# A change to a kernel

A Trainium2 kernel in raw Bass. Each change is traced through the code before it is run; then its result is given, and at the end why.

## The inputs

From the reference program:

~~~python
kernel_name = 'mk_perceiver_d2_seqx_r2_5acb4f'
~~~

The reference program's inputs, by name, type and shape:

~~~text
x: float32 [32, 32, 512]
ctx_1024: float32 [32, 257, 512]
L0_xattn_Wq: float32 [512, 512]
L0_xattn_bq: float32 [512]
L0_xattn_Wk: float32 [512, 512]
L0_xattn_bk: float32 [512]
L0_xattn_Wv: float32 [512, 512]
L0_xattn_bv: float32 [512]
L0_xattn_Wo: float32 [512, 512]
L0_xattn_bo: float32 [512]
L0_attn_Wq: float32 [512, 512]
L0_attn_Wk: float32 [512, 512]
L0_attn_Wv: float32 [512, 512]
L0_attn_gate_w: float32 [512, 512]
L0_attn_gate_b: float32 [512]
L0_attn_p_w: float32 [512, 512]
L0_attn_p_b: float32 [512]
L0_attn_out_w: float32 [512, 512]
L0_attn_out_b: float32 [512]
L0_attn_clock_w: float32 [512, 16]
L0_attn_clock_b: float32 [16]
L0_attn_ln1_g: float32 [512]
L0_attn_ln1_b: float32 [512]
L0_attn_ln2_g: float32 [512]
L0_attn_ln2_b: float32 [512]
L0_attn_mlp_w1: float32 [512, 2048]
L0_attn_mlp_b1: float32 [2048]
L0_attn_mlp_w2: float32 [2048, 512]
L0_attn_mlp_b2: float32 [512]
L0_ffn_Wg: float32 [512, 2048]
L0_ffn_bg: float32 [2048]
L0_ffn_Wu: float32 [512, 2048]
L0_ffn_bu: float32 [2048]
L0_ffn_Wd: float32 [2048, 512]
L0_ffn_bd: float32 [512]
L0_ffn_Wq: float32 [512, 512]
L0_ffn_keys: float32 [4, 64, 2, 64]
L0_ffn_down_embed: float32 [2048, 512]
L0_ffn_up_embed: float32 [2048, 512]
L1_xattn_ln_g: float32 [512]
L1_xattn_ln_b: float32 [512]
L1_xattn_Wq: float32 [512, 1024]
L1_xattn_Wkv: float32 [512, 2048]
L1_xattn_Wm: float32 [512, 1024]
L1_xattn_Wo: float32 [1024, 512]
L1_xattn_bo: float32 [512]
L1_attn_A: float32 [128]
L1_attn_Wb: float32 [512, 128]
L1_attn_bb: float32 [128]
L1_attn_Wc: float32 [128, 512]
L1_attn_bc: float32 [512]
L1_attn_Wd: float32 [512, 512]
L1_attn_bd: float32 [512]
L1_attn_Wdelta: float32 [512, 128]
L1_attn_bdelta: float32 [128]
L1_ffn_fast_b: float32 [16, 16]
L1_ffn_w_fc: float32 [2048, 512]
L1_ffn_w_proj: float32 [512, 2048]
L1_ffn_u: float32 [2048, 16]
L1_ffn_v: float32 [16, 512]
L1_ffn_gate: float32 []
~~~

## The kernel

This version passes the check below. Parts that the changes do not touch are left out, as marked.

~~~python
import numpy as np
import concourse.bass as bass
from concourse import mybir
from contextlib import ExitStack
B, L, D = 32, 32, 512
N = B * L
M = 257
KT_ = D // 128
TT = N // 128
C2 = N // 512
F = 2048
NQ = F // 512
# ... lines 13 to 15 left out
INNER = HD1 * H1
# ... lines 17 to 20 left out
GROUPS = [(w, half) for w in ("dk", "dv", "dq") for half in range(2)]
EARLY = (0, 1, 2, 3, 5)
EPS = 1e-5
def constant_tables():
# ... lines 25 to 30 left out
    base = np.where(np.arange(32)[None, :] < 17, np.cos(ang), np.sin(ang))
# ... lines 32 to 58 left out
TABLE_AT, at = {}, 0
# ... lines 60 to 68 left out
COLUMN_AT, at = {}, 0
# ... lines 70 to 73 left out
def perceiver(nc, dram, out):
# ... lines 75 to 80 left out
    with ctx:
        def sb(name, shape, dt=f32):
            return ctx.enter_context(nc.sbuf_tensor(name, shape, dt))
        def sem(name):
            return ctx.enter_context(nc.semaphore(name))
        consts = sb("consts", [128, TABLE_COLS])
        cols = sb("cols", [128, COLUMN_COLS])
        def tab(name, rows=128):
            a, n = TABLE_AT[name]
            return consts[0:rows, a:a + n]
# ... lines 91 to 93 left out
        XT = sb("XT", [128, 4, N])
        small = sb("small", [128, 64])
        moments = sb("moments", [128, 96])
        scales = sb("scales", [128, 80])
        f32r = mybir.dt.float32r
        last_high, last_low = sb("last_high", [128, 4, 32], f32r), sb("last_low", [128, 4, 32], f32r)
        last_raw = tab("rot").rearrange("p (k b) -> p k b", k=4)
        PIECES = 8
        with ExitStack() as until_last:
            def shared(name, shape):
                return until_last.enter_context(nc.sbuf_tensor(name, shape, f32))
            Y = shared("Y", [128, 4, N])
            XN = shared("XN", [128, 4, N])
            H = shared("H", [128, 2, 4, N])
            arena = shared("arena", [128, 6, 4, 512])
            RN = 18048
            R = shared("R", [128, RN])
        def over(n):
            until_last.enter_context(nc.sbuf_tensor(f"skip{len(skips)}", [128, n], f32))
            skips.append(n)
        skips = []
        with ExitStack() as until_last:
            def part(name, shape):
                return until_last.enter_context(nc.sbuf_tensor(name, shape, f32r))
# ... lines 118 to 120 left out
            over(2 * 2048)
            piece_high = part("piece_high", [128, PIECES, 4, 128])
            piece_low = part("piece_low", [128, PIECES, 4, 128])
            xn_high, xn_low = part("xn_high", [128, 4, N]), part("xn_low", [128, 4, N])
        with ExitStack() as until_last:
            def shared_r(name, shape):
                return until_last.enter_context(nc.sbuf_tensor(name, shape, f32r))
            over(10240)
# ... lines 129 to 136 stand in the diff
            over(1192)
            cth = shared_r("cth", [128, 4, 2, 256])
        with ExitStack() as until_last:
            over(28672 + N)
            z2_parts = until_last.enter_context(nc.sbuf_tensor("z2_parts", [128, N], f32r))
            over(9280 - 2 * N)
            v_parts = until_last.enter_context(nc.sbuf_tensor("v_parts", [128, 2, 4, 16], f32r))
            over(9448 - 9408)
            tern_more = until_last.enter_context(nc.sbuf_tensor("tern_more", [128, 2, 4, 512], f32r))
# ... lines 146 to 151 stand in the diff
            over(4096)
            late_high = rounded_part("late_high", [128, 2, 4, 512])
# ... lines 154 to 156 left out
            over(4608)
            lq_low, lk_low = rounded_part("lq_low", [128, 4, N]), rounded_part("lk_low", [128, 4, N])
            first_high = rounded_part("first_high", [128, 2, 4, 512])
        with ExitStack() as until_last:
            def small_ints(name, shape):
                return until_last.enter_context(nc.sbuf_tensor(name, shape, mybir.dt.bfloat16))
            over(28672 + 10752)
            rank_eq, count_eq = small_ints("rank_eq", [128, 256, 8]), small_ints("count_eq", [128, 128, 8])
            iota8, rank8 = small_ints("iota8", [128, 64, 8]), small_ints("rank8", [128, 1, 8])
            keys8, counts8 = small_ints("keys8", [128, 2 * PH, 8]), small_ints("counts8", [128, PH, 8])
        rank_eq, count_eq, iota8, rank8, keys8, counts8 = (x[:, :, :] for x in (rank_eq, count_eq, iota8, rank8, keys8, counts8))
        Yh, Yl = sb("Yh", [128, 4, N], f32r), sb("Yl", [128, 4, N], f32r)
        Hh, Hl = sb("Hh", [128, 4, N], f32r), sb("Hl", [128, 4, N], f32r)
        tern_up, tern_down = sb("tern_up", [128, 2, 4, 512], f32r), sb("tern_down", [128, 16, 512], f32r)
        def region(spec, base=R, limit=RN):
            got, at = {}, 0
            for name, shape in spec:
                n = int(np.prod(shape))
                ap = base[:, at:at + n]
                if len(shape) == 2:
                    ap = ap.rearrange("p (a b) -> p a b", a=shape[0])
                elif len(shape) == 3:
                    ap = ap.rearrange("p (a b c) -> p a b c", a=shape[0], b=shape[1])
                got[name] = ap
                at += n
            assert at <= limit, (at, limit)
            return got
        banks = [ctx.enter_context(nc.psum_tensor(f"bank{i}", [128, 512], f32)) for i in range(8)]
        act_bank_full, act_bank_free = sem("act_bank_full"), sem("act_bank_free")
        dve_bank_full, dve_bank_free = sem("dve_bank_full"), sem("dve_bank_free")
        slot_full = [sem(f"slot_full{i}") for i in range(6)]
        spilled = [sem(f"spilled{i}") for i in range(2)]
# ... lines 189 to 194 stand in the diff
        in_small = sem("in_small")
        xn_tile = sem("xn_tile")
        a_std, a_var = sem("a_std"), sem("a_var")
        cx_ready, top_ready, topexp_ready = sem("cx_ready"), sem("top_ready"), sem("topexp_ready")
        w_ready, w_stored, m_loaded, mt_ready, m_zero = (sem("w_ready"), sem("w_stored"), sem("m_loaded"),
                                                         sem("mt_ready"), sem("m_zero"))
        n_var, n_std = sem("n_var"), sem("n_std")
        out_stored = sem("out_stored")
        S = {n: sem(n) for n in (
            "b_ckln", "b_clock", "b_gsp", "b_gcs", "b_gcp", "b_pdif", "b_pexp", "b_sq", "b_rn", "b_cos",
            "a_khi", "a_qhi", "a_whi", "a_wlo", "a_chi", "a_clo", "a_nm", "a_xn", "a_ahi", "a_ctx", "c_topin", "c_topexp", "c_p", "c_kb", "c_fac", "c_ee", "c_mul", "c_y", "c_wq",
            "w_high", "w_low", "x_high", "x_low", "h_high", "h_low",
            "d_self", "d_zero", "d_max", "d_ct", "d_chi", "d_clo", "d_whi", "d_wlo", "d_last",
            "d_lhi", "d_llo", "d_xhi", "d_xlo", "d_phi", "d_plo", "d_kv",
            "e_a", "e_sp", "e_cum", "e_exp", "e_hh", "e_wd", "e_wdb", "f_abs", "f_rs", "f_round", "f_tern",
            "f_vhi", "f_vlo", "f_yhi", "f_hi", "f_q", "f_lo", "f_zhi", "n_plain")}
        class Units:
            def __init__(self, banks):
                self.banks, self.at, self.n = banks, {}, 0
# ... lines 214 to 218 left out
        UA, UV = Units(banks[0:4]), Units(banks[4:8])
# ... lines 220 to 268 left out
        for g_, (w, half) in enumerate(GROUPS):
            plan((w, half), rows4(PROJ[w][0], 0, PROJ[w][1] + 512 * half), g_ % 2)
        for half in range(2):
            plan(("dw", half), rows4("L1_xattn_Wo", 512 * half), half)
        dp_used = {}
        piece_used = {}
        released = {}
        def W(name):
            return arena[:, slot_of[name], :, :]
# ... lines 278 to 288 left out
        NS = region([("st", (TT, 6)), ("mv", (TT, 2)), ("std", (1, TT)), ("std1", (1, TT)), ("ratio", (1, TT)), ("warm", (1, 1))],
                    base=moments, limit=96)
        RB = region([("v", (8, 16, 33)), ("ot", (4, N)), ("reset", (1, N)), ("ck", (1, N)), ("p", (4, 256)), ("p2", (1, N)),
                     ("out", (8, 128)), ("rg", (1, N)), ("cw", (4, 16)), ("t", (2, N)), ("pm", (1, 32)), ("lg", (1, N))])
        RC = region([("sim", (8, 512)), ("kb", (4, 128)), ("Tx", (8, PH, 32)), ("Ex", (8, PH, 32)), ("Ry", (8, PH, 64)),
# ... lines 294 to 297 left out
        RT = RC
        CWQ = XN[:, 2:4].rearrange("p a b -> p (a b)").rearrange("p (k n) -> p k n", k=4)
# ... lines 300 to 316 stand in the diff
        EE = [RC["sim"][:, 0:4].rearrange("p t n -> p (t n)"), RC["sim"][:, 4:8].rearrange("p t n -> p (t n)"),
              RC["s"].rearrange("p t n -> p (t n)")]
        ct = H[:, 0, 0:2, :].rearrange("p k (b m) -> p (k b m)", b=2).rearrange("p (k b m) -> p k b m", k=4, b=2)
        ct_first = arena[:, 3, :, :].rearrange("p k (b m) -> p k b m", b=2)
        def batch_keys(bb):
            keys = kts[bb // 2 % 2].rearrange("p o i m -> p o (i m)")
            return keys[:, :, 289 * (bb % 2):289 * (bb % 2) + 289]
# ... lines 324 to 330 stand in the diff
        RF = region([("z", (1, N)), ("z2", (1, N)), ("r", (4, 512))])
        vT = R[:, 9216:9280].rearrange("p (k n) -> p k n", k=4)
        u_raw, u_row, proj_row = R[:, 14568:16616], R[:, 16616:17128], R[:, 17128:17640]
        sum_in = [R[:, 14656:15168], arena[:, 2:4, :, :].rearrange("p s a b -> p (s a b)")[:, 3472:3984]]
        SCALE = region([("sums", (2, 16)), ("total", (1, 4)), ("s", (1, 20)), ("rs", (1, 20))], base=scales, limit=80)
# ... lines 336 to 367 left out
        def normed(eng, l, c):
            eng.wait_ge(act_bank_free, UA.at[("feat", l, c, 3)] + 1)
# ... lines 370 to 375 left out
        def tl(t):
            return slice(128 * t, 128 * t + 128)
        block = ctx.enter_context(nc.Block())
        @block.tensor
        def _(pe):
            stage = [0]
            mm = nc.tensor.matmul
# ... lines 383 to 387 left out
            def open_act(key):
                u = UA.new(key)
                if u >= 4:
                    pe.wait_ge(act_bank_free, u - 3)
                return UA.banks[u % 4]
            def open_dve(key):
                u = UV.new(key)
                if u >= 4:
                    pe.wait_ge(dve_bank_free, u - 3)
                return UV.banks[u % 4]
            def on_act(key):
                pe.wait_ge(act_bank_free, UA.at[key] + 1)
            def on_dve(key):
                pe.wait_ge(dve_bank_free, UV.at[key] + 1)
# ... lines 402 to 665 left out
            def split_linear(b, name, o, high, low, c, new=False):
                n = piece_no[(name, o)]
                pe.wait_ge(S["w_low"], n + 1)
                for k in range(4):
                    if new:
                        pe.wait_ge(S["x_low"], 4 * c + k + 1)
                    wh, wl = piece_high[:, n % PIECES, k, :], piece_low[:, n % PIECES, k, :]
# ... lines 673 to 728 left out
            def factors_in(n):
# ... lines 730 to 733 left out
                linear(b[:, :], W(("ce", j)), tl(t % 4), Y, ch(t // 4)).then_inc(act_bank_full, 1)
# ... lines 735 to 743 left out
            def factors_out(n):
# ... lines 745 to 756 left out
                else:
                    linear(b[:, :], W(("cf", j)), tl(t % 4), SJ[j % 3], ch(t // 4)).then_inc(dve_bank_full, 1)
# ... lines 759 to 780 left out
            def memory(pr, units):
                pe.wait_ge(S["d_clo"], pr + 1)
                for o in units:
                    b = open_dve(("mem", pr, o)) if o in (2, 3) else open_act(("mem", pr, o))
                    for k in range(4):
                        wh, wl = wmh[:, o // 4, k, tl(o % 4)], wml[:, o // 4, k, tl(o % 4)]
                        for n_, (w_, c_) in enumerate(((wh, cth), (wh, ctl), (wl, cth))):
                            last = mm(b[:, :].rearrange("p (a c) -> p a c", a=2), w_, c_[:, k, :, :],
                                      start=(k == 0 and n_ == 0), stop=(k == 3 and n_ == 2))
                    last.then_inc(dve_bank_full if o in (2, 3) else act_bank_full, 1)
            def last_memory():
                on_act(("mrow", 1))
                b = open_act("m256")
                for o in range(OT1):
                    last = nc.tensor.transpose(b[:, 32 * o:32 * o + 32], last_rows[0:32, tl(o)], tab("ident", 32)[:, 0:32])
# ... lines 796 to 801 stand in the diff
                        for o in range(4):
                            n = 4 * g_ + o
# ... lines 804 to 817 stand in the diff
                        b = open_dve(("vt", bb, blk, half))
                        for o in range(4):
                            last = nc.tensor.transpose(b[:, tl(o)], kts[bb // 2 % 2][:, 4 * half + o, bb % 2, 128 * blk:128 * blk + 128],
                                                       tab("ident"))
# ... lines 822 to 845 left out
                        last = nc.tensor.transpose(b[:, tl(g)], probs(bb, g, 128 * blk, 128), tab("ident"))
# ... lines 847 to 852 left out
            def weighted(bb):
# ... lines 854 to 856 left out
                def part(lhs, rhs, first, row, stop):
                    for g in range(4):
                        for c in range(4):
                            a = 128 * (4 * (g // 2) + c) + 64 * (g % 2)
                            last = mm(b[32 * c:32 * c + 32, 64 * g:64 * g + 64], lhs[:, 128 * g + 32 * c:128 * g + 32 * c + 32],
                                      rhs[:, a:a + 64], start=(first and g == 0), stop=stop, tile_position=(row, 32 * c),
                                      skip_group_check=True)
# ... lines 864 to 870 stand in the diff
            pe.wait_ge(S["d_wlo"], 2)
            memory(0, range(4, 7))
            features(3, 1)
            memory(0, range(7, 8))
            pe.wait_ge(S["d_llo"], 1)
            for h in range(2):
                b = open_act(("mrow", h))
# ... lines 878 to 891 left out
            for pr in range(PAIRS):
# ... lines 893 to 899 left out
                pe.wait_ge(S["d_self"], pr + 1)
# ... lines 901 to 903 left out
                if pr:
                    out_rows(pr - 1)
# ... lines 906 to 916 stand in the diff
                prob_blocks(b0)
                fill(4)
# ... lines 919 to 965 left out
            def ed_then(b, o, c):
                mm(b[:, :], RE["wc"][:, 0, tl(o)], RE["hh"][:, 0, ch(c)], start=False, stop=True).then_inc(dve_bank_full, 1)
# ... lines 968 to 991 left out
            def low_rank_mix(c):
                on_act(("z", c))
                b = open_act(("z2", c))
                mm(b[0:LR, :], FB, RF["z"][0:16, 0, ch(c)], start=True, stop=True).then_inc(act_bank_full, 1)
# ... lines 996 to 1051 left out
        def _(act):
            end_stage, step = common(act, act_step)
            fn = nc.scalar.activation
            def unit(key):
                u = UA.at[key]
                act.wait_ge(act_bank_full, u + 1)
                return UA.banks[u % 4]
            def copy_out(dst, src):
                fn(dst, src, ACT.Copy).then_inc(act_bank_free, 1)
# ... lines 1061 to 1229 left out
            def normed_high(c, k):
                act.wait_ge(act_bank_free, UA.at[("feat", 1, c, k)] + 1)
                fn(xn_high[:, k, ch(c)], XN[:, k, ch(c)], ACT.Copy).then_inc(S["x_high"], 1)
            def inputs(c):
                for k in range(4):
                    b = unit(("feat", 1, c, k))
                    fn(XN[:, k, ch(c)], b[:, :], ACT.Identity, scale=col(LNS[1]["g"], k), bias=col(LNS[1]["b"], k)
                       ).then_inc(act_bank_free, 1)
# ... lines 1238 to 1249 left out
            for j in range(NQ):
                for i, (o, c) in enumerate(b1_order(j)):
# ... lines 1252 to 1255 left out
                    fn(hid_raw[:, n % 2], b[:, :], ACT.Gelu, bias=col("L0_attn_mlp_b1", 4 * j + o)).then_inc(act_bank_free, 1)
                    act.wait_ge(act_bank_free, UA.at[("b1", j, o, c)] + 1)
                    fn(hid_high[:, o, ch(c)], hid_raw[:, n % 2], ACT.Copy).then_inc(S["h_high"], 1)
# ... lines 1259 to 1277 left out
            for c in range(C2):
                fn(y_high[:, :, ch(c)], Y[:, :, ch(c)], ACT.Copy).then_inc(S["x_high"], 1)
# ... lines 1280 to 1297 left out
            def hidden_high(u):
                j, o, c = u // 8, u // 2 % 4, u % 2
                vrow(("cu", j, o, c))
                fn(hid_high[:, o, ch(c)], RC["s"][:, u % 4, :], ACT.Copy).then_inc(S["h_high"], 1)
            for j in range(NQ):
                for o in range(4):
                    for c in range(C2):
# ... lines 1305 to 1310 left out
                        fn(RC["s"][:, u % 4, :], b[:, :], ACT.Silu, bias=col("L0_ffn_bg", 4 * j + o)
                           ).then_inc(act_bank_free, 1)
# ... lines 1313 to 1327 left out
            def hidden(j, t):
                b = unit(("ce", j, t))
                fn(SJ[j % 3][:, t % 4, ch(t // 4)], b[:, :], ACT.Silu).then_inc(act_bank_free, 1)
# ... lines 1331 to 1333 left out
            act.wait_ge(dve_bank_full, UV.at[("cd", 3, C2 - 1, 3)] + 1)
# ... lines 1335 to 1337 left out
            for n in range(4, TT * NQ):
# ... lines 1339 to 1343 left out
                elif j < NQ:
                    if j >= 3 and t == 0:
                        act.wait_ge(dve_bank_full, UV.at[("cf", j - 3, TT - 1)] + 1)
                    hidden(j, t)
            act.wait_ge(S["d_last"], 16)
            fn(last_high[:, :, :], last_raw, ACT.Copy).then_inc(S["d_lhi"], 1)
            act.wait_ge(dve_bank_full, UV.at[("cf", 1, TT - 1)] + 1)
            for h in range(2):
                act.wait_ge(slot_full[slot_of[("dm", h)]], 16 * load_no[("dm", h)])
                fn(wmh[:, h], W(("dm", h)), ACT.Copy).then_inc(S["d_whi"], 1)
# ... lines 1354 to 1356 left out
            fn(cth[:, :, :, :], ct_first, ACT.Copy).then_inc(S["d_chi"], 1)
            features(3, 0)
            end_stage()
            def split_high(pr):
                act.wait_ge(S["d_ct"], 32 * (pr + 1))
                act.wait_ge(act_bank_full, UA.at[("mem", pr - 1, OT1 - 1)] + 1)
                fn(cth[:, :, :, :], ct, ACT.Copy).then_inc(S["d_chi"], 1)
# ... lines 1364 to 1378 stand in the diff
                    b = unit(("sc", bb, g))
                    act.wait_ge(S["d_max"], 2 * bb + g // 2 + 1)
# ... lines 1381 to 1387 stand in the diff
                b = unit(("ot", pr))
                at_ = 64 * (pr % (CB // 2))
                copy_out(OUT1[:, :, at_:at_ + 64].rearrange("p o (i q) -> p i o q", i=2),
                         b[:, :].rearrange("p (i o q) -> p i o q", i=2, o=8))
            deviations(3, 1)
            fn(dx_high[:, :, ch(0)], XN[:, :, ch(0)], ACT.Copy).then_inc(S["d_xhi"], 1)
# ... lines 1394 to 1396 left out
            for c, more in ((1, (7,)),):
                features(3, c)
                normed(act, 3, c)
                fn(dx_high[:, :, ch(c)], XN[:, :, ch(c)], ACT.Copy).then_inc(S["d_xhi"], 1)
                memory(0, more)
            for h in range(2):
# ... lines 1403 to 1419 stand in the diff
            for pr in range(PAIRS):
                b0, b1 = 2 * pr, 2 * pr + 1
# ... lines 1422 to 1438 left out
            act.wait_ge(act_bank_free, UA.at[("lt", 4, 3)] + 1)
# ... lines 1440 to 1443 left out
            fn(small[:, 34:35], small[:, 33:34], ACT.Ln, bias=tab("one")).then_inc(S["e_a"], 1)
# ... lines 1445 to 1447 left out
            for c in range(C2):
# ... lines 1449 to 1451 left out
                fn(RE["z"][:, 0, ch(c)], b[:, :], ACT.Identity, bias=col("L1_attn_bdelta")).then_inc(act_bank_free, 1)
            act.wait_ge(act_bank_free, UA.at[("dl", C2 - 1)] + 1)
# ... lines 1454 to 1463 left out
            fn(v_parts[:, 0], vT, ACT.Copy).then_inc(S["f_vhi"], 1)
            for n in range(2, 4):
                ternary(n)
            def inputs(c):
                for k in range(4):
                    fn(Yh[:, k, ch(c)], unit(("feat", 5, c, k))[:, :], ACT.Copy).then_inc(S["f_yhi"], 1)
# ... lines 1470 to 1473 left out
            def low_rank_mix(c):
                fn(Z2[:, ch(c)], unit(("z2", c))[0:LR, :], ACT.Copy, scale=col("gate", 0, LR)).then_inc(S["f_zhi"], 1)
# ... lines 1476 to 1478 left out
            act.wait_ge(act_bank_free, UA.at[("z2", 0)] + 1)
            def f_up(j, c, outs=range(4)):
                if j:
                    act.wait_ge(dve_bank_full, UV.at[("fp", j - 1, c, 3)] + 1)
                for o in outs:
# ... lines 1484 to 1487 left out
                    fn(RF["r"][:, n % 4, :], b[:, :], ACT.Relu, scale=SCALE["s"][:, 0, 4 * j + o:4 * j + o + 1]
                       ).then_inc(act_bank_free, 1)
                    act.wait_ge(act_bank_free, UA.at[("ff", j, c, o)] + 1)
# ... lines 1491 to 1493 left out
            act.wait_ge(act_bank_free, UA.at[("feat", 5, 1, 3)] + 1)
# ... lines 1495 to 1497 left out
            act.wait_ge(act_bank_free, UA.at[("z2", 1)] + 1)
# ... lines 1499 to 1510 left out
        def _(dve):
            end_stage, step = common(dve, dve_step)
            v = nc.vector
            def unit(key):
                u = UV.at[key]
                dve.wait_ge(dve_bank_full, u + 1)
                return UV.banks[u % 4]
            def on_act(key):
                dve.wait_ge(act_bank_free, UA.at[key] + 1)
            def stored(key):
                dve.wait_ge(dve_bank_free, UV.at[key] + 1)
# ... lines 1522 to 1535 left out
            def standardise(l, c, between=None):
# ... lines 1537 to 1544 left out
                for t in range(4 * c, 4 * c + 4):
                    v.tensor_scalar(spec["z"](t), row_bank(l, t)[:, :], NS["mv"][:, t, 0:1],
                                    NS["std"][:, 0, t:t + 1], ALU.subtract, ALU.mult).then_inc(dve_bank_free if c else act_bank_free, 1)
# ... lines 1548 to 1886 left out
            def spread(j, t):
# ... lines 1888 to 1898 left out
                if n >= 2:
                    dve.wait_ge(dve_bank_full, UV.at[("pt", (n - 2) // TT, (n - 2) % TT)] + 1)
# ... lines 1901 to 1905 left out
            def weigh(j, t):
# ... lines 1907 to 1909 left out
                v.tensor_tensor(x, b[:, :].rearrange("p (e n) -> p e n", e=4), x, ALU.mult).then_inc(dve_bank_free, 1)
# ... lines 1911 to 1915 left out
            for j in range(NQ):
                for o in range(4):
                    for c in range(C2):
# ... lines 1919 to 1924 left out
                        v.scalar_tensor_tensor(RC["s"][:, u % 4, :], b[:, :], col("L0_ffn_bu", 4 * j + o), RC["s"][:, u % 4, :],
                                               ALU.add, ALU.mult).then_inc(dve_bank_free, 1)
# ... lines 1927 to 1949 left out
            def from_factors(n):
                j, t = n // TT, n % TT
                if n >= STEPS - 4:
                    b = unit(("cf", j, t))
                    v.tensor_tensor(XT[:, :, tl(t)], b[:, :].rearrange("p (o n) -> p o n", o=4), XT[:, :, tl(t)], ALU.add
                                    ).then_inc(dve_bank_free, 1)
                else:
                    add_to_stream(("cf", j, t), t % 4, t // 4)
            def memory_low(h):
                dve.wait_ge(S["d_whi"], h + 1)
                v.tensor_tensor(wml[:, h], W(("dm", h)), wmh[:, h].bitcast(f32), ALU.subtract).then_inc(S["d_wlo"], 1)
# ... lines 1961 to 1970 left out
            dve.wait_ge(S["d_lhi"], 1)
            v.tensor_tensor(last_low[:, :, :], last_raw, last_high[:, :, :].bitcast(f32), ALU.subtract).then_inc(S["d_llo"], 1)
# ... lines 1973 to 1978 left out
            v.tensor_tensor(ctl[:, :, :, :], ct_first, cth[:, :, :, :].bitcast(f32), ALU.subtract).then_inc(S["d_clo"], 1)
            end_stage()
            memory_low(1)
            def split_low(pr):
                dve.wait_ge(S["d_chi"], pr + 1)
                v.tensor_tensor(ctl[:, :, :, :], ct, cth[:, :, :, :].bitcast(f32), ALU.subtract
                                ).then_inc(S["d_clo"], 1)
# ... lines 1986 to 1993 stand in the diff
                        b = unit(("vt", bb, blk, half))
                        v.tensor_copy(RD["vt"][:, 2 * (bb % 2) + blk, 512 * half:512 * half + 512], b[:, :]).then_inc(dve_bank_free, 1)
            def maxima(bb):
                for half in range(2):
                    x = 16 + 4 * (bb % 2) + 2 * half
                    for par in range(2):
                        u = UA.at[("sc", bb, 2 * half + par)]
# ... lines 2001 to 2003 left out
                    v.tensor_scalar(small[:, x:x + 2], small[:, x:x + 2], -HD1 ** -0.5, None, ALU.mult).then_inc(S["d_max"], 1)
            def memory(pr):
# ... lines 2006 to 2012 stand in the diff
                v.tensor_tensor(RDx["aot"][:, i, :].rearrange("p (g d) -> p g d", g=4),
                                b[:, 0:256].rearrange("p (g d) -> p g d", g=4),
                                small[:, 24 + 4 * i:28 + 4 * i].unsqueeze(2).to_broadcast([128, 4, 64]), ALU.mult
                                ).then_inc(dve_bank_free, 1)
            def output(cc):
                for o in range(4):
                    x = XT[:, o, cs(cc)]
                    v.scalar_tensor_tensor(x, unit(("dw", cc, o))[:, 0:CT], col("L1_xattn_bo", o), x, ALU.add, ALU.add
                                           ).then_inc(dve_bank_free, 1)
# ... lines 2022 to 2025 left out
            for c in range(C2):
                dve.wait_ge(S["d_xhi"], c + 1)
                v.tensor_tensor(dx_low[:, :, ch(c)], XN[:, :, ch(c)], dx_high[:, :, ch(c)].bitcast(f32), ALU.subtract
                                ).then_inc(S["d_xlo"], 1)
# ... lines 2030 to 2034 left out
            for pr in range(PAIRS):
                b0, b1 = 2 * pr, 2 * pr + 1
                maxima(b0)
                values(b0)
                values(b1)
# ... lines 2040 to 2048 stand in the diff
                    for blk in range(2):
                        v.tensor_copy(RD["pt"][:, 2 * (bb % 2) + blk, :], unit(("prT", bb, blk))[:, :]).then_inc(dve_bank_free, 1)
                v.tensor_copy(RDx["ptail"][:, 0, :], unit(("ptail", pr))[:, :]).then_inc(dve_bank_free, 1)
                if pr + 2 < PAIRS:
                    split_low(pr + 2)
                elif pr == PAIRS - 1:
# ... lines 2055 to 2079 left out
            def rounded_up(n, j):
                row = unit(("rs", j))
                def factors():
                    at_ = slice(512 * j, 512 * j + 512)
                    dve.wait_ge(in_small, 112)
                    v.tensor_tensor(u_row[0:LR], u_raw[0:LR, at_], row[0:LR, :], ALU.mult).then_inc(dve_bank_free, 1)
# ... lines 2086 to 2090 left out
            v.tensor_copy(proj_row, unit(("rs", "p"))[:, :]).then_inc(dve_bank_free, 1)
# ... lines 2092 to 2105 left out
            for c in range(C2):
                b = unit(("bb", c))
                v.scalar_tensor_tensor(bbar[:, ch(c)], b[:, :], col("L1_attn_bb"), dl[:, ch(c)], ALU.add, ALU.mult
                                       ).then_inc(dve_bank_free, 1)
# ... lines 2110 to 2116 left out
            dve.wait_ge(dve_bank_free, UV.at[("bb", C2 - 1)] + 1)
# ... lines 2118 to 2123 left out
            v.tensor_tensor(v_parts[:, 1], vT, v_parts[:, 0].bitcast(f32), ALU.subtract).then_inc(S["f_vlo"], 1)
# ... lines 2125 to 2132 left out
            def inputs_low(c):
                if c:
                    on_act(("ff", 0, 0, 2))
                for k in range(4):
                    dve.wait_ge(S["f_yhi"], 4 * c + k + 1)
                    b = UA.banks[UA.at[("feat", 5, c, k)] % 4]
                    v.tensor_tensor(Yl[:, k, ch(c)], b[:, :], Yh[:, k, ch(c)].bitcast(f32), ALU.subtract).then_inc(act_bank_free, 1)
# ... lines 2140 to 2142 left out
            def low_rank(c):
                dve.wait_ge(S["f_zhi"], c + 1)
                v.scalar_tensor_tensor(Z2[32:48, ch(c)], UA.banks[UA.at[("z2", c)] % 4][32:48, :],
                                       cols[32:48, COLUMN_AT["gate"]:COLUMN_AT["gate"] + 1], Z2[32:48, ch(c)].bitcast(f32),
                                       ALU.mult, ALU.subtract).then_inc(act_bank_free, 1)
# ... lines 2148 to 2153 left out
            def f_add(j, c):
                for o in range(4):
                    x = XT[:, o, ch(c)]
                    v.scalar_tensor_tensor(x, unit(("fp", j, c, o))[:, :], SCALE["s"][:, 0, 16 + o:17 + o], x, ALU.mult, ALU.add
                                           ).then_inc(dve_bank_free, 1)
# ... lines 2159 to 2177 left out
        def _(pool):
# ... lines 2179 to 2185 left out
            pool.wait_ge(dve_bank_full, UV.at[("cu", NQ - 1, 3, C2 - 1)] + 1)
            pool.wait_ge(S["h_low"], 32 + 8 * NQ)
            for c in range(C2):
                for k in range(4):
                    g.tensor_tensor(Y[:, k, ch(c)], y_high[:, k, ch(c)].bitcast(f32), y_low[:, k, ch(c)].bitcast(f32), ALU.add
# ... lines 2191 to 2214 stand in the diff
            for n in range(8 * NQ):
                pool.wait_ge(S["f_hi"], n + 1)
# ... lines 2217 to 2219 left out
        def _(sp):
# ... lines 2221 to 2231 left out
            sp.dma_start(ctm, dram["ctx32"]).then_inc(in_ctx32, 16)
            sp.dma_start(consts[:, :], dram["tables"]).then_inc(in_consts, 16)
            sp.dma_start(cols[:, :], dram["columns"]).then_inc(in_consts, 16)
            sp.dma_start(xtm, dram["x_tokens"]).then_inc(in_xtm, 16)
            for i in range(2):
                sp.dma_start(RA["bias"][:, i, :], dram["first_bias"][i:i + 1, :].to_broadcast([128, D])).then_inc(in_small, 16)
            load(0)
            load(1)
            sp.wait_ge(dve_bank_full, UV.at[("ldk", TT - 1)] + 1)
            sp.wait_ge(act_bank_full, UA.at[("ldk", TT - 2)] + 1)
            sp.dma_start(ctxT32[:, :, :], dram["ctx32T"]).then_inc(S["a_ctx"], 16)
            load(2)
            load(3)
            sp.dma_start(XT[:, :, :], dram["xT"].rearrange("(k p) n -> p k n", p=128)).then_inc(in_xT, 16)
# ... lines 2246 to 2253 left out
            for b4 in range(4):
                sp.dma_start(RA["m"][32 * b4:32 * b4 + 32, :, 32 * b4:32 * b4 + 32], skew[b4]).then_inc(m_loaded, 16)
# ... lines 2256 to 2261 left out
            sp.dma_start(RB["cw"], dram["L0_attn_clock_w"].rearrange("(k p) n -> p k n", p=128)).then_inc(in_small, 16)
# ... lines 2263 to 2271 left out
            sp.dma_start(RC["kb"], dram["key_blocks"]).then_inc(S["c_kb"], 16)
            sp.dma_start(last_raw, dram["ctx_lastT"].rearrange("(k p) b -> p k b", p=128)).then_inc(S["d_last"], 16)
# ... lines 2274 to 2276 left out
                load(i)
            two = dram["ctxT"].rearrange("(k p) (b m) -> p k b m", p=128, m=M)
# ... lines 2279 to 2291 stand in the diff
                             ).then_inc(q_full[pr % 2], 16)
            load(D_FIRST)
# ... lines 2294 to 2299 left out
            load_ct(1, ct)
            at_ = D_FIRST + 4
# ... lines 2302 to 2312 stand in the diff
            def load_sums(n):
                if n >= 2:
                    sp.wait_ge(S["f_abs"], n - 1)
                i = n % 16
                src = dram["w_fc"][128 * i:128 * i + 128, :] if n < 16 else \
                    dram["w_proj"][128 * (i // 4):128 * (i // 4) + 128, 512 * (i % 4):512 * (i % 4) + 512]
# ... lines 2319 to 2332 left out
            sp.wait_ge(dve_bank_full, UV.at[("mem", PAIRS - 1, 3)] + 1)
            sp.dma_start(e_delta_b, dram["L1_delta_b"].rearrange("(k p) n -> p k n", p=128)).then_inc(S["e_wdb"], 16)
# ... lines 2335 to 2340 left out
            sp.dma_start(u_raw[0:LR, :], dram["uT"]).then_inc(in_small, 16)
            sp.dma_start(RE["wc"][:, 0, :], dram["L1_attn_Wc"]).then_inc(in_small, 16)
            sp.dma_start(vT, dram["vT"].rearrange("(k p) n -> p k n", p=128)).then_inc(in_small, 16)
            sp.dma_start(FB, dram["fast_bT"]).then_inc(in_small, 16)
# ... lines 2345 to 2347 left out
            for c in range(C2):
                for o in range(4):
                    sp.wait_ge(dve_bank_free, UV.at[("fp", NQ - 1, c, o)] + 1)
# ... lines 2351 to 2383 left out
    for part in range(2):
# ... lines 2385 to 2398 left out
        got["uT"][32 * i:32 * i + 16] = a["L1_ffn_u"].T
    return got
def kernel(**inputs):
    import concourse.bacc as _bacc
    from concourse.bass_utils import run_bass_kernel_spmd as _run
    nc = _bacc.Bacc("TRN2", target_bir_lowering=False, num_devices=1)
    arrays = layouts(inputs)
    f32 = mybir.dt.float32
# ... lines 2407 to 2412 stand in the diff
    return np.ascontiguousarray(r.results[0]["out_xT"].T).reshape(B, L, D)
~~~

## The check

Each version is built for the chip and then run in the instruction-level simulator with its race detector on. The run must end, and the outputs must be finite and agree with the reference within bounds. A version can fail by a data race, a semaphore race, a deadlock, NaN or inf, wrong values, a read of memory that it has not written, or a refusal by the build. The simulator fills memory that was never written with NaN and refuses most reads of bytes that still belong to an earlier tile.

## Change 1, to the kernel above

~~~diff
--- before.py
+++ after.py
@@ -129,8 +129,8 @@
             ctl = shared_r("ctl", [128, 4, 2, 256])
             wmh = shared_r("wmh", [128, 2, 4, 512])
             over(2 * 2048)
-            dp_high = shared_r("dp_high", [128, 4, 4, 128])
-            dp_low = shared_r("dp_low", [128, 4, 4, 128])
+            dp_high_even = shared_r("dp_high_even", [128, 4, 4, 128])
+            dp_low_even = shared_r("dp_low_even", [128, 4, 4, 128])
             wml = shared_r("wml", [128, 2, 4, 512])
             over(10304)
             dx_high = shared_r("dx_high", [128, 4, N])
@@ -146,6 +146,11 @@
             over(N)
             u_parts = until_last.enter_context(nc.sbuf_tensor("u_parts", [128, F], f32r))
         dx_low = y_low
+        with ExitStack() as until_last:
+            over(28672 + 10304)
+            dp_high_odd = until_last.enter_context(nc.sbuf_tensor("dp_high_odd", [128, 4, 4, 128], f32r))
+            dp_low_odd = until_last.enter_context(nc.sbuf_tensor("dp_low_odd", [128, 4, 4, 128], f32r))
+        dp_high, dp_low = [dp_high_even, dp_high_odd], [dp_low_even, dp_low_odd]
         with ExitStack() as until_last:
             def rounded_part(name, shape):
                 return until_last.enter_context(nc.sbuf_tensor(name, shape, f32r))
@@ -189,6 +194,8 @@
         q_full = [sem(f"q_full{i}") for i in range(2)]
         raw_full = [sem(f"raw_full{i}") for i in range(8)]
         sums_full = [sem(f"sums_full{i}") for i in range(2)]
+        tail_full = [sem(f"tail_full{i}") for i in range(2)]
+        last_stored = sem("last_stored")
         stage_done = sem("stage_done")
         act_step, dve_step, pool_step = sem("act_step"), sem("dve_step"), sem("pool_step")
         in_consts, in_xT, in_xtm, in_ctx32 = sem("in_consts"), sem("in_xT"), sem("in_xtm"), sem("in_ctx32")
@@ -300,17 +307,20 @@
         hid_raw = R[:, 16384:16384 + 1024].rearrange("p (i n) -> p i n", i=2)
         SJ = [H[:, 0], H[:, 1], XN]
         R2 = R[:, 10304:14400]
-        RD = region([("tail", (8, 128)), ("vtail", (1, 1024)), ("pt", (4, 512))], base=R2, limit=4096)
+        RD = region([("vtail", (2, 1024)), ("pt", (4, 512))], base=R2, limit=4096)
         RD["vt"] = Y[:, :, :]
         kts = [R[:, 5152 * i:5152 * i + 5152].rearrange("p (o i m) -> p o i m", o=8, i=2) for i in range(2)]
         last_rows = R[:, 9248:10272]
         RDm = region([("m256", (8, 32))], base=R[:, 14400:15592], limit=1192)
-        RDa = region([("p", (4, 612)), ("kv", (2, 8, 64))], base=arena[:, 2:4, :, :].rearrange("p s a b -> p (s a b)"), limit=4096)
+        RDa = region([("p", (4, 612)), ("k", (2, 8, 64))], base=arena[:, 2:4, :, :].rearrange("p s a b -> p (s a b)"), limit=4096)
         XNf = XN[:, :, :].rearrange("p a b -> p (a b)")
         RDx = region([("o", (8, CT)), ("q", (2, 8, 64)), ("ptail", (1, 512)), ("aot", (2, 256))], base=XNf, limit=4096)
         OUT1 = RDx["o"]
         stage_out = [R[:, 5152:5152 + 4096].rearrange("p (b o t) -> p b o t", b=PAIRS, o=4),
                      XNf.rearrange("p (b o t) -> p b o t", b=PAIRS, o=4)]
+        stage_rows = [R[:, 5152:5152 + 4096].rearrange("p (t n) -> p t n", t=TT), XNf.rearrange("p (t n) -> p t n", t=TT)]
+        def stored_groups(g):
+            return sum(16 * (4 if GROUPS[i][0] == "dv" else 1) for i in range(g % 2, g, 2))
         norms = H[:, 0, 2, 0:128]
         gate_buf, p_buf = [H[:, 1, 0, :], H[:, 1, 3, :]], [H[:, 1, 1, :], RB["p2"][:, 0, :]]
         first_out = [RB["lg"][:, 0, :], gate_buf[0], p_buf[0], H[:, 1, 2, :]]
@@ -324,7 +334,6 @@
         def probs(bb, g, a, n):
             at_ = 320 * (bb % 2) + (a + 33 if bb % 2 else a)
             return RDa["p"][:, g, at_:at_ + n]
-        tail = RD["tail"].rearrange("p o (i m) -> p o i m", i=2)
         RE = region([("dl", (1, N)), ("bb", (1, N)), ("z", (2, N)), ("t", (2, N)), ("reset", (1, N)), ("hh", (1, N)),
                      ("wc", (1, 512))])
         RE["sh"] = R[:, 13544:13544 + N].rearrange("p (b l) -> p b l", l=L)
@@ -796,6 +805,18 @@
                 last.then_inc(act_bank_full, 1)
             def projections():
                 for g_, (w, half) in enumerate(GROUPS):
+                    high, low = dp_high[g_ % 2], dp_low[g_ % 2]
+                    if w == "dv":
+                        pe.wait_ge(S["d_plo"], 4 * g_ + 4)
+                        for t in range(TT):
+                            b = open_act((w, half, t % 4, t // 4))
+                            for k in range(4):
+                                for i, (x_, w_) in enumerate(((dx_high, high), (dx_low, high), (dx_high, low))):
+                                    last = mm(b[:, :].rearrange("p (o n) -> p o n", o=4), x_[:, k, tl(t)], w_[:, :, k, :],
+                                              start=(k == 0 and i == 0), stop=(k == 3 and i == 2))
+                            last.then_inc(act_bank_full, 1)
+                        dp_used[g_] = (act_bank_full, UA.n)
+                        continue
                     for c in range(C2):
                         if g_ == 0:
                             pe.wait_ge(S["d_xlo"], c + 1)
@@ -804,14 +825,13 @@
                             pe.wait_ge(S["d_plo"], n + 1)
                             b = open_act((w, half, o, c))
                             for k in range(4):
-                                wh, wl = dp_high[:, o, k, :], dp_low[:, o, k, :]
+                                wh, wl = high[:, o, k, :], low[:, o, k, :]
                                 for i, (w_, x_) in enumerate(((wh, dx_high), (wh, dx_low), (wl, dx_high))):
                                     last = mm(b[:, :], w_, x_[:, k, ch(c)], start=(k == 0 and i == 0), stop=(k == 3 and i == 2))
                             last.then_inc(act_bank_full, 1)
-                            if c == C2 - 1:
-                                dp_used[n] = (act_bank_full, UA.n)
-                            elif n == 1:
+                            if c == 0 and n == 1:
                                 last_memory()
+                    dp_used[g_] = (act_bank_full, UA.n)
             def value_blocks(bb):
                 for blk in range(2):
                     for half in range(2):
@@ -864,7 +884,9 @@
                     return last
                 part(RD["pt"][:, 2 * i], RD["vt"][:, 2 * i], True, 0, False)
                 part(RD["pt"][:, 2 * i + 1], RD["vt"][:, 2 * i + 1], False, 0, False)
-                part(RDx["ptail"][64 * i:64 * i + 33, 0], RD["vtail"][64 * i:64 * i + 33, 0], False, 64 * i, True
+                if i == 0:
+                    pe.wait_ge(tail_full[bb // 2 % 2], 32 * (bb // 4 + 1))
+                part(RDx["ptail"][64 * i:64 * i + 33, 0], RD["vtail"][64 * i:64 * i + 33, bb // 2 % 2], False, 64 * i, True
                      ).then_inc(dve_bank_full, 1)
             pe.wait_ge(S["d_wlo"], 1)
             memory(0, range(4))
@@ -906,11 +928,6 @@
                 value_blocks(b1)
                 attention_scores(b1)
                 fill(2, 3)
-                for half in range(2):
-                    b = open_dve(("vtail", pr, half))
-                    for o in range(4):
-                        last = nc.tensor.transpose(b[:, tl(o)], RD["tail"][:, 4 * half + o, :], tab("ident"))
-                    last.then_inc(dve_bank_full, 1)
                 if pr and pr % (CB // 2) == 0:
                     on_act(("ot", pr - 1))
                     output(pr // (CB // 2) - 1)
@@ -1364,15 +1381,16 @@
             def memory(pr, units):
                 for o in units:
                     if pr == 1:
-                        act.wait_ge(spilled[0], 16 * len(GROUPS) // 2)
+                        act.wait_ge(spilled[0], stored_groups(len(GROUPS)))
+                        act.wait_ge(last_stored, 16)
                     copy_out(kts[pr % 2][:, o, :, 0:256], unit(("mem", pr, o))[:, :].rearrange("p (i m) -> p i m", i=2))
             def d_piece_high(n):
                 if n < 4 * len(GROUPS):
                     name = GROUPS[n // 4]
-                    if n >= 4:
-                        act.wait_ge(*dp_used[n - 4])
+                    if n >= 8:
+                        act.wait_ge(*dp_used[n // 4 - 2])
                     act.wait_ge(slot_full[slot_of[name]], 16 * load_no[name])
-                    fn(dp_high[:, n % 4], W(name)[:, :, tl(n % 4)], ACT.Copy).then_inc(S["d_phi"], 1)
+                    fn(dp_high[n // 4 % 2][:, n % 4], W(name)[:, :, tl(n % 4)], ACT.Copy).then_inc(S["d_phi"], 1)
             def exponentials(bb):
                 for g in range(4):
                     x = 4 * (bb % 2) + g
@@ -1381,7 +1399,7 @@
                     if bb >= 2:
                         act.wait_ge(dve_bank_full, UV.at[("ptail", bb // 2 - 1)] + 1)
                     else:
-                        act.wait_ge(S["d_zero"], 2)
+                        act.wait_ge(S["d_zero"], 1)
                     fn(RDa["p"][:, g, 320 * (bb % 2):320 * (bb % 2) + 289], b[:, 0:289], ACT.Exp, bias=small[:, 16 + x:17 + x], scale=HD1 ** -0.5,
                        accum_out=small[:, 24 + x:25 + x]).then_inc(act_bank_free, 1)
             def out_rows(pr):
@@ -1403,17 +1421,20 @@
                 copy_out(last_rows[0:32, ch(h)], unit(("mrow", h))[0:32, :])
             for g_, (w, half) in enumerate(GROUPS):
                 if g_ >= 2:
-                    act.wait_ge(spilled[g_ % 2], 16 * (g_ // 2))
+                    act.wait_ge(spilled[g_ % 2], stored_groups(g_))
                 elif g_ == 1:
                     act.wait_ge(S["d_xlo"], C2)
                 for c in range(C2):
                     for o in range(4):
-                        copy_out(stage_out[g_ % 2][:, 8 * c:8 * c + 8, o, :],
-                                 unit((w, half, o, c))[:, :].rearrange("p (b t) -> p b t", t=64))
-                        if c == C2 - 1:
+                        b = unit((w, half, o, c))
+                        if w == "dv":
+                            copy_out(stage_rows[g_ % 2][:, 4 * c + o, :], b[:, :])
+                        else:
+                            copy_out(stage_out[g_ % 2][:, 8 * c:8 * c + 8, o, :], b[:, :].rearrange("p (b t) -> p b t", t=64))
+                        if (c, o) == (0, 1) and g_ == 0:
+                            copy_out(RDm["m256"], unit("m256")[:, 0:256].rearrange("p (o b) -> p o b", o=8))
+                        if c == 0:
                             d_piece_high(4 * g_ + o + 4)
-                        elif 4 * g_ + o == 1:
-                            copy_out(RDm["m256"], unit("m256")[:, 0:256].rearrange("p (o b) -> p o b", o=8))
                 if g_ == 0:
                     split_high(1)
             memory(1, [o for o in EARLY if o not in (2, 3)])
@@ -1986,8 +2007,8 @@
             def d_piece_low(n):
                 if n < 4 * len(GROUPS):
                     dve.wait_ge(S["d_phi"], n + 1)
-                    v.tensor_tensor(dp_low[:, n % 4], W(GROUPS[n // 4])[:, :, tl(n % 4)], dp_high[:, n % 4].bitcast(f32),
-                                    ALU.subtract).then_inc(S["d_plo"], 1)
+                    v.tensor_tensor(dp_low[n // 4 % 2][:, n % 4], W(GROUPS[n // 4])[:, :, tl(n % 4)],
+                                    dp_high[n // 4 % 2][:, n % 4].bitcast(f32), ALU.subtract).then_inc(S["d_plo"], 1)
             def values(bb):
                 for blk in range(2):
                     for half in range(2):
@@ -2006,7 +2027,8 @@
                 for o in (2, 3):
                     b = unit(("mem", pr, o))
                     if pr == 1:
-                        dve.wait_ge(spilled[0], 16 * len(GROUPS) // 2)
+                        dve.wait_ge(spilled[0], stored_groups(len(GROUPS)))
+                        dve.wait_ge(last_stored, 16)
                     v.tensor_copy(kts[pr % 2][:, o, :, 0:256], b[:, :].rearrange("p (i m) -> p i m", i=2)).then_inc(dve_bank_free, 1)
             def weighted(bb):
                 b, i = unit(("pv", bb)), bb % 2
@@ -2040,9 +2062,6 @@
                 maxima(b1)
                 if pr and pr + 1 < PAIRS:
                     memory(pr + 1)
-                for half in range(2):
-                    v.tensor_copy(RD["vtail"][:, 0, 512 * half:512 * half + 512], unit(("vtail", pr, half))[:, :]
-                                  ).then_inc(dve_bank_free, 1)
                 if pr and pr % (CB // 2) == 0:
                     output(pr // (CB // 2) - 1)
                 for bb in (b0, b1):
@@ -2191,24 +2210,19 @@
                                     ).then_inc(S["c_y"], 1)
             end_stage()
             pool.wait_ge(act_bank_full, UA.at[("dq", 1, 3, C2 - 1)] + 1)
-            g.memset(RD["tail"], 0.0).then_inc(S["d_zero"], 1)
             g.memset(RDa["p"], 0.0).then_inc(S["d_zero"], 1)
-            pool.wait_ge(S["d_zero"], 2)
             pool.wait_ge(act_bank_free, UA.at["m256"] + 1)
             for pr in range(PAIRS):
-                pool.wait_ge(S["d_kv"], 32 * (pr + 1))
+                pool.wait_ge(S["d_kv"], 16 * (pr + 1))
                 if pr == 1:
-                    pool.wait_ge(spilled[0], 16 * len(GROUPS) // 2)
+                    pool.wait_ge(spilled[0], stored_groups(len(GROUPS)))
+                    pool.wait_ge(last_stored, 16)
                 elif pr >= 2:
                     pool.wait_ge(act_bank_full, UA.at[("sc", 2 * (pr - 2) + 1, 3)] + 1)
-                if pr:
-                    pool.wait_ge(dve_bank_full, UV.at[("vtail", pr - 1, 1)] + 1)
                 last_key = RDm["m256"][:, :, 2 * pr:2 * pr + 2].unsqueeze(3)
                 own = kts[pr % 2].rearrange("p o i m -> p o (i m)")[:, :, 256:322].rearrange("p o (i m) -> p o i m", i=2)
                 g.tensor_copy(own[:, :, :, 0:1], last_key)
-                g.tensor_copy(tail[:, :, :, 0:1], last_key)
-                g.tensor_copy(own[:, :, :, 1:33], RDa["kv"][:, 0].rearrange("p o (i t) -> p o i t", i=2))
-                g.tensor_copy(tail[:, :, :, 1:33], RDa["kv"][:, 1].rearrange("p o (i t) -> p o i t", i=2)
+                g.tensor_copy(own[:, :, :, 1:33], RDa["k"][:, pr % 2].rearrange("p o (i t) -> p o i t", i=2)
                               ).then_inc(S["d_self"], 1)
             end_stage()
             end_stage()
@@ -2279,13 +2293,15 @@
             def load_ct(pr, dst):
                 for i in range(2):
                     sp.dma_start(dst[:, :, i, :], two[:, :, 2 * pr + i, 0:256]).then_inc(S["d_ct"], 16)
-            spill = dram["spill"]
+            spill, value_rows = dram["spill"], dram["value_rows"]
             def load_pair(pr):
-                if pr:
-                    sp.wait_ge(S["d_self"], pr)
-                for w in range(2):
-                    sp.dma_start(RDa["kv"][:, w].rearrange("p (g o) t -> p g (o t)", g=2), spill[2 * w:2 * w + 2, pr].rearrange("g p n -> p g n")
-                                 ).then_inc(S["d_kv"], 16)
+                if pr >= 2:
+                    sp.wait_ge(S["d_self"], pr - 1)
+                    sp.wait_ge(dve_bank_full, UV.at[("pv", 2 * (pr - 2) + 1)] + 1)
+                sp.dma_start(RDa["k"][:, pr % 2].rearrange("p (g o) t -> p g (o t)", g=2), spill[0:2, pr].rearrange("g p n -> p g n")
+                             ).then_inc(S["d_kv"], 16)
+                for i in range(2):
+                    sp.dma_start(RD["vtail"][64 * i:64 * i + 33, pr % 2], value_rows[2 * pr + i]).then_inc(tail_full[pr % 2], 16)
                 if pr >= 2:
                     sp.wait_ge(act_bank_full, UA.at[("sc", 2 * (pr - 2) + 1, 3)] + 1)
                 sp.dma_start(RDx["q"][:, pr % 2].rearrange("p (g o) t -> p g (o t)", g=2), spill[4:6, pr].rearrange("g p n -> p g n")
@@ -2302,11 +2318,21 @@
             for g_, name in enumerate(GROUPS):
                 load(at_ + g_)
                 w, half = name
+                if g_ == 0:
+                    sp.wait_ge(act_bank_free, UA.at[("mrow", 1)] + 1)
+                    sp.dma_start(value_rows[:, 0, :], last_rows[0:32, :]).then_inc(last_stored, 16)
                 sp.wait_ge(act_bank_free, UA.at[(w, half, 3, C2 - 1)] + 1)
-                sp.dma_start(spill[g_].rearrange("b p n -> p b n"), stage_out[g_ % 2].rearrange("p b o t -> p b (o t)")
-                             ).then_inc(spilled[g_ % 2], 16)
+                if w == "dv":
+                    by_quarter = value_rows.rearrange("(t b) m n -> b m t n", b=4)
+                    for b4 in range(4):
+                        sp.dma_start(by_quarter[b4, 1:33, :, 512 * half:512 * half + 512], stage_rows[g_ % 2][32 * b4:32 * b4 + 32]
+                                     ).then_inc(spilled[g_ % 2], 16)
+                else:
+                    sp.dma_start(spill[g_].rearrange("b p n -> p b n"), stage_out[g_ % 2].rearrange("p b o t -> p b (o t)")
+                                 ).then_inc(spilled[g_ % 2], 16)
             for i in range(2):
-                sp.wait_ge(spilled[i], 16 * len(GROUPS) // 2)
+                sp.wait_ge(spilled[i], stored_groups(len(GROUPS) + i))
+            sp.wait_ge(last_stored, 16)
             sp.wait_ge(S["d_plo"], 4 * len(GROUPS))
             sp.wait_ge(act_bank_full, UA.at[("dq", 1, 3, C2 - 1)] + 1)
             load_pair(0)
@@ -2407,6 +2433,7 @@
     dram = {k: nc.dram_tensor(f"in_{k}", v.shape, f32, kind="ExternalInput").ap() for k, v in arrays.items()}
     dram["scratch"] = nc.dram_tensor("scratch", (32, 2048), f32).ap()
     dram["spill"] = nc.dram_tensor("spill", (len(GROUPS), PAIRS, 128, 256), f32).ap()
+    dram["value_rows"] = nc.dram_tensor("value_rows", (B, 33, INNER), f32).ap()
     out = nc.dram_tensor("out_xT", (D, N), f32, kind="ExternalOutput").ap()
     perceiver(nc, dram, out)
     r = _run(nc, [{f"in_{k}": v for k, v in arrays.items()}], core_ids=[0])
~~~

### Trace

1. Inventory, in diff order.
 - `dp_high`/`dp_low` become lists of even and odd buffers. The odd pair is overlaid after `over(28672 + 10304)`.
 - New semaphores are `tail_full[2]` and `last_stored`.
 - `RD` loses `tail` and `vtail` becomes (2, 1024). `RDa["kv"]` becomes `k`. `stage_rows` and `stored_groups` are new.
 - PE: `dv` groups are computed with tokens on the partitions; `dp_used` is kept per group; `last_memory` is still called after the second unit; the `vtail` transposes go; a `tail_full` wait is added.
 - ACT: `spilled` counts, the `d_piece_high` trigger and wait, `stage_rows` copies, and `d_zero` 1.
 - DVE: piece index by parity, new waits, `vtail` copies removed.
 - Pool: the tail memset and copies go; `d_kv` is waited at 16 per pair.
 - SP: `load_pair` is gated two pairs back, and stores to the new DRAM tensor `value_rows` are added.

2. Base addresses, in fp32 columns from the common base. Y is 0..4096, XN ..8192, H ..16384, arena ..28672, R 28672..46720. R begins at 28672, so `over(28672 + 10304)` puts `dp_high_odd` (4·4·128 = 2048) at R 10304..12352 and `dp_low_odd` at R 12352..14400.

3. Who else owns R 10304..14400? The overlay block gives: `over(10240)`; `ctl` 2048 → 12288; `wmh` 4096 → 16384; `over(2 * 2048)` → 20480; `dp_high_even` → 22528; `dp_low_even` → 24576; `wml` 4096 → 28672; `over(10304)` → 38976; then `dx_high` [128, 4, 1024] = 4096 → 43072. Since 38976 − 28672 = 10304, `dx_high` is R 10304..14400. Check: `over(1192)` follows, matching `RDm` at `R[:, 14400:15592]`, so the sum is consistent. The odd pair covers `dx_high` exactly: `dp_high_odd` is its k = 0, 1 and `dp_low_odd` its k = 2, 3.

4. Is `dx_high` still live when the odd pair is written? In `projections`, every group reads it: `(wh, dx_high)`, `(wl, dx_high)`, and for `dv` the stationary `x_[:, k, tl(t)]`. It is live from group 0 through group 5.

5. First trips. ACT at g_=0, c=0, o=0 takes `unit(("dk", 0, 0, 0))`, copies it out, and calls `d_piece_high(4)`. There n = 4, so `if n >= 8` is false; the only wait is `slot_full` of group 1. It writes `dp_high[1][:, 0]` = R 10304..10816, which is `dx_high[:, 0, 0:512]`. Meanwhile PE goes on to o=1, c=0, whose matmuls read `dx_high[:, 0, ch(0)]`, the same bytes. PE needs only `d_plo` ≥ 2 and a free bank (four banks), neither of which follows the ACT write or holds it back. Nothing orders the two.

6. Does a later wait close it? n = 5 writes `dx_high[:, 0, 512:1024]`, which PE has yet to read for c=1 of group 0 and DVE may still be reading for `dx_low` of chunk 1. ACT's `S["d_xlo"], C2` wait comes only at `g_ == 1`. DVE then writes `dp_low[1][:, 0]` = `dx_high[:, 2, 0:512]` after `d_phi` 5, also without any wait for PE. Groups 0's c=1 matmuls therefore use weights where activations should be. Apart from the race, values would be wrong from there on.

7. Are the even buffers sound? n = 8..11 wait on `dp_used[0]`, recorded after all eight units of group 0, so `dp_high_even` is not rewritten early. The `m256` order agrees on both engines: PE opens it after n=1, c=0 and ACT drains it after `(c, o) == (0, 1)`. No bank cycle shows here.

8. Store counts. `stored_groups(2)` = 16, (3) = 16, (4) = 16+64 = 80, (5) = 80, (6) = 96, (7) = 96. One spill store gives 16 and a `dv` group four stores give 64, so every parity sum waits for everything issued before it. Shapes: `by_quarter[b4, 1:33, :, 512*half...]` is (32, 8, 512), and `stage_rows[...][32*b4:32*b4+32]` is the same. `value_rows[:, 0, :]` is (32, 1024), as is `last_rows[0:32, :]`. All 33 rows per batch are written before being read, with SP waiting on `last_stored` and both `spilled`.

9. `dv` matmul operands: the moving `w_[:, :, k, :]` is 4·128 = 512 columns, and the output is one 2 KiB bank, within the limit. `stage_rows[1]` in XNf follows the same `stored_groups(g_)` wait as `stage_out[1]`.

10. `vtail` at R 10304..12352 is loaded after `dq` 1,3,1 is full, so `dx_high` and the odd pair are both finished. Reloading for pr ≥ 2 waits for `pv` of pair pr−2, the last reader. `tail_full` needs 32·(bb//4+1): pairs 0 and 1 need 32 on their own parity, pair 2 needs 64. Two DMAs of 16 give that.

11. `d_kv`: pair pr+1's load may now be issued while pair pr's is in flight, both on one semaphore. Could `16 * (pr + 1)` be met by mixed increments? The Trainium skill's DMA page says two DMAs in flight sharing a semaphore can pass a threshold before the first has landed. Previously `S["d_self"], pr` kept them apart; now `pr - 1` does not. The later `load_pair` call sites are left out, so this is a possible second fault, reached only after the projections.

12. Weighing. The overlap of the odd piece buffers with `dx_high` is arithmetic on printed lines and does not depend on a schedule. It is met in group 0, where ACT's write of `dp_high_odd[:, 0]` is unordered with PE's reads of `dx_high`. Wrong values would follow too, but the unordered write and read on the same bytes is met first. The `d_kv` sharing comes later and is less certain. Forecast: the race detector reports a data race.

Verdict before the run: it fails with a data race (chance of passing: 4 in 100).

### Result

The version read memory that it had not written, or went out of bounds.

~~~text
RuntimeError: Attempt to read data for sbuf tensor dx_high (id: 36) accessed memory that's potentially conflicting with
  - dp_low_odd (line 152, 
~~~

## Trying a fix

Steps 3 and 5 found it: `dx_high` (id: 36) is read where `dp_low_odd` (line 152; the list is cut) was written. Repair: high halves in slots 2 and 3, low halves in place over the raw weights, `load` after the group's matmuls, and step 11's `d_kv` split by parity.

~~~diff
--- before.py
+++ after.py
@@ -129,7 +129,7 @@
             ctl = shared_r("ctl", [128, 4, 2, 256])
             wmh = shared_r("wmh", [128, 2, 4, 512])
-            over(2 * 2048)
+            dp_low_slots = shared_r("dp_low_slots", [128, 2, 4, 512])
             dp_high_even = shared_r("dp_high_even", [128, 4, 4, 128])
-            dp_low_even = shared_r("dp_low_even", [128, 4, 4, 128])
+            dp_high_odd = shared_r("dp_high_odd", [128, 4, 4, 128])
             wml = shared_r("wml", [128, 2, 4, 512])
             over(10304)
@@ -147,9 +147,6 @@
             u_parts = until_last.enter_context(nc.sbuf_tensor("u_parts", [128, F], f32r))
         dx_low = y_low
-        with ExitStack() as until_last:
-            over(28672 + 10304)
-            dp_high_odd = until_last.enter_context(nc.sbuf_tensor("dp_high_odd", [128, 4, 4, 128], f32r))
-            dp_low_odd = until_last.enter_context(nc.sbuf_tensor("dp_low_odd", [128, 4, 4, 128], f32r))
-        dp_high, dp_low = [dp_high_even, dp_high_odd], [dp_low_even, dp_low_odd]
+        dp_high = [dp_high_even, dp_high_odd]
+        dp_low = [dp_low_slots[:, i, :, :].rearrange("p k (o n) -> p o k n", o=4) for i in range(2)]
         with ExitStack() as until_last:
             def rounded_part(name, shape):
@@ -196,4 +193,5 @@
         sums_full = [sem(f"sums_full{i}") for i in range(2)]
         tail_full = [sem(f"tail_full{i}") for i in range(2)]
+        k_full = [sem(f"k_full{i}") for i in range(2)]
         last_stored = sem("last_stored")
         stage_done = sem("stage_done")
@@ -2214,5 +2212,5 @@
             pool.wait_ge(act_bank_free, UA.at["m256"] + 1)
             for pr in range(PAIRS):
-                pool.wait_ge(S["d_kv"], 16 * (pr + 1))
+                pool.wait_ge(k_full[pr % 2], 16 * (pr // 2 + 1))
                 if pr == 1:
                     pool.wait_ge(spilled[0], stored_groups(len(GROUPS)))
@@ -2300,5 +2298,5 @@
                     sp.wait_ge(dve_bank_full, UV.at[("pv", 2 * (pr - 2) + 1)] + 1)
                 sp.dma_start(RDa["k"][:, pr % 2].rearrange("p (g o) t -> p g (o t)", g=2), spill[0:2, pr].rearrange("g p n -> p g n")
-                             ).then_inc(S["d_kv"], 16)
+                             ).then_inc(k_full[pr % 2], 16)
                 for i in range(2):
                     sp.dma_start(RD["vtail"][64 * i:64 * i + 33, pr % 2], value_rows[2 * pr + i]).then_inc(tail_full[pr % 2], 16)
@@ -2317,5 +2315,4 @@
             at_ = D_FIRST + 4
             for g_, name in enumerate(GROUPS):
-                load(at_ + g_)
                 w, half = name
                 if g_ == 0:
@@ -2323,4 +2320,5 @@
                     sp.dma_start(value_rows[:, 0, :], last_rows[0:32, :]).then_inc(last_stored, 16)
                 sp.wait_ge(act_bank_free, UA.at[(w, half, 3, C2 - 1)] + 1)
+                load(at_ + g_)
                 if w == "dv":
                     by_quarter = value_rows.rearrange("(t b) m n -> b m t n", b=4)
~~~

No piece buffer touches `dx_high` any more. `ct_first` in slot 3 is read before PE's first projection unit, so ACT may write `dp_high_odd` there. The moved `load` follows PE's last read of that slot's low half. It likely loads group `g_ + 2`; if `at_` meant another index, the wait could deadlock. The interleaved in-place subtract must also pass the simulator's byte tracking, and left-out code may hide another fault. Chance of passing: 66 in 100.

The patched version passed the check.

The run confirms the patched version as a whole (not run on a chip). It cures the fault: no piece buffer shares columns with `dx_high`. In exchange, each next weight load is now issued only after ACT has drained the current group. That the group's slots are 0 and 1, and that `load(at_ + g_)` fetches group `g_ + 2`, were guesses at left-out lines. The `k_full` split was not tested alone.

## Why change 1 failed

The rule comes from the check's description: most reads are refused where the bytes still belong to an earlier tile. Before the change both piece buffers lay in arena slots 2 and 3, at columns 20480 to 24576 from the common base, apart from the activations. A chip would be harmed: the code itself destroys activations that five further groups still need (not run).

The trace in hindsight. Step 12 went wrong in the ranking: "the unordered write and read on the same bytes is met first". It took a race report to come before the ownership refusal. Yet `pe.wait_ge(S["d_plo"], n + 1)` orders group 1's reads after the odd pair's first low write. Those reads are wrong on every schedule with no race needed, so the refusal should have been ranked at least as high.

Step 6 overstates: "Groups 0's c=1 matmuls therefore use weights where activations should be". The first unit of c = 1 is merely unordered with piece 5, since its bank needs only the second unit's copy, which ACT issues before that piece. The second is not forced either: its bank needs the third unit's copy, also issued before it. The third is: its bank needs the copy of `(o, c) = (2, 0)`, issued after piece 5.

Step 11's suspicion about `S["d_kv"]` was not reached by the failing run. The patched version gives each parity its own `k_full`, so no run shows whether the shared semaphore would have failed.

To carry over. When a buffer is added by overlay, add up the offsets of every tensor on those columns and find their last reads. If a later read through the old name is ordered after the new write, expect the simulator's ownership refusal, and do not assume that a race report comes first.
